# A change to a kernel

A Trainium2 kernel in Tile for eight cores. Each change is traced through the code before it is run; then its result is given, and at the end why.

## The inputs

From the reference program:

~~~python
kernel_name = 'mk_xattn_seq_d2_seqx_r2_0ebb34'
~~~

The reference program's inputs, by name, type and shape, before any split over the cores:

~~~text
x: bfloat16 [4, 2048, 512]
ctx_1024: bfloat16 [4, 77, 512]
L0_xattn_Wq: bfloat16 [512, 512]
L0_xattn_Wk: bfloat16 [512, 512]
L0_xattn_Wv: bfloat16 [512, 512]
L0_xattn_gamma_x: bfloat16 [512]
L0_xattn_beta_x: bfloat16 [512]
L0_xattn_gamma_f: bfloat16 [512]
L0_xattn_beta_f: bfloat16 [512]
L1_xattn_W_qkv: bfloat16 [1536, 512]
L1_xattn_b_qkv: bfloat16 [1536]
L1_xattn_W_o: bfloat16 [512, 512]
L1_xattn_b_o: bfloat16 [512]
L1_xattn_ln_gamma: bfloat16 [512]
L1_xattn_ln_beta: bfloat16 [512]
~~~

## The kernel

This version passes the check below.

~~~python
import numpy as np
import ml_dtypes
import concourse.bass as bass
import concourse.tile as tile
from concourse import mybir
from concourse.libnrt import (
    PhysicalAddress,
    get_dma_mask_from_physical,
    logical_to_physical_core_id,
)
BF = mybir.dt.bfloat16
F32 = mybir.dt.float32
AF = mybir.ActivationFunctionType
ALU = mybir.AluOpType
POOL = mybir.EngineType.Pool
SP = mybir.EngineType.SP
D = 512
NK = 77
SCALE = 1.0 / float(np.sqrt(32.0))
EPS = 1e-5
LO, HI = 2.0 ** -50, 2.0 ** 50
ORDER = """
    wu.13 cb xb.0 ca xa.0 xb.1 cl xl.0 cr ct.1 xr.0 pm.0 cn cte.1:a pme.0 xn.0 ct.0 qg.1:a qg.3 bq xb.2 cte.0 bqe
    xa.2 xb.3 tr.0.0 xl.2 tre.0.0 qg.2:a k.0 xa.3 qg.0 xr.2 xa.1 xl.3 v.0 xb.4 xn.2:p ke.0:a xb.5 xr.3 xl.1 p.0.0
    xa.4 ve.0:a xb.7 xa.5 xn.3 qc.0 xa.7 xb.6 pe.0.0 tr.0.3 ce.0 tre.0.3 tr.0.2 xr.1 xl.4 s.0.0 xl.7 xn.1:p xa.6
    vc.0:d tre.0.2:a p.0.3 e.0.0.1 e.0.0.0 p.0.2 pe.0.3:d xl.6 lw xr.4 xr.6 xr.7 xn.4:p tr.0.1 xn.6:a pe.0.2:d
    w.0.0.0 s.0.3 xl.5 tre.0.1 w.0.0.1 e.0.3.1 xn.7 pm.1 p.0.1 wr.0.0 pme.1 e.0.3.0 wn.0.0 k.1 xr.5 pe.0.1 td.3
    x1.0:p s.0.2 ke.1 w.0.3.0 e.0.2.0 xn.5:p w.0.3.1 ty.0 v.1 wr.0.3 e.0.2.1 wn.0.3 w.0.2.0 ve.1:a s.0.1 x1.3:p
    w.0.2.1 td.2 p.0.7 wr.0.2 e.0.1.1 wn.0.2 x1b.0 ty.3 p.1.0 e.0.1.0 x1.2 ty.2 pe.0.7 w.0.1.0 pe.1.0 qc.1 w.0.1.1
    ce.1 p.0.5 wr.0.1 vc.1 wn.0.1 s.1.0 x1.1 pe.0.5 p.1.3 e.1.0.1 ty.1 x1b.2 e.1.0.0 p.1.2 pe.1.3 x1b.3 s.0.5
    pe.1.2:d w.1.0.0 e.0.5.0 p.0.4 x1b.1 e.0.5.1 w.1.0.1 pe.0.4 p.1.1 wr.1.0 wn.1.0 s.1.3 pe.1.1:d yt.0 w.0.5.0
    e.1.3.1 w.0.5.1 p.0.6 wr.0.5 e.1.3.0 wn.0.5 x1.5 s.1.1 pe.0.6 w.1.3.0 ty.5 e.1.1.1 w.1.3.1 o.0 wr.1.3 e.1.1.0
    wn.1.3 s.0.6 oa.0 w.1.1.0 e.0.6.1 t2.3 ob.0 w.1.1.1 x1b.5 p.1.5 e.0.6.0 wr.1.1 og.0 wn.1.1 ol.0 t2e.3 s.1.2
    pe.1.5:d yt.1 w.0.6.0 or.0 e.1.2.1 w.0.6.1 on.0 o.3 wr.0.6 e.1.2.0 ga.0:p wn.0.6 s.1.5 oa.3 x1.6:p w.1.2.0
    e.1.5.0 w.1.2.1 ob.3 o.1 e.1.5.1 wr.1.2 | og.3 wn.1.2 gb.0:p ol.3 tr.1.6 oa.1 s.0.4 or.3 on.3:a w.1.5.0 tre.1.6
    x1b.6 w.1.5.1 t2.2 ob.1 e.0.4.0 p.1.6 t2e.2:d e.0.4.1 ga.3:p wr.1.5 og.1 wn.1.5 o.2 ol.1 pe.1.6 gb.3 or.1 on.1:a
    w.0.4.0 oa.2 t2.5 w.0.4.1 s.1.6 t2e.5 wr.0.4 ga.1:p ob.2 e.1.6.0 o.5 wn.0.4 e.1.6.1 gb.1:p og.2 x1.4 w.1.6.0
    ol.2 oa.5 tr.1.4 or.2 s.0.7 on.2:p tre.1.4:a ob.5 w.1.6.1 e.0.7.0 p.1.4 wr.1.6 og.5 wn.1.6 e.0.7.1 t2.6 ol.5
    x1b.4 pe.1.4 w.0.7.0 ga.2 w.0.7.1 t2e.6:d or.5 s.1.4 on.5:a wr.0.7 gb.2:p wn.0.7 o.6 e.1.4.0 x1.7 ga.5:p e.1.4.1
    tr.1.7 oa.6 w.1.4.0 tre.1.7:a w.1.4.1 ob.6 x1b.7 p.1.7 wr.1.4 og.6 wn.1.4 ol.6 fl.0 or.6 gb.5 pe.1.7 t2.4 on.6:a
    t2e.4:d s.1.7 o.4 e.1.7.0 ga.6 gb.6 e.1.7.1 w.1.7.0 oa.4 w.1.7.1 ob.4 wr.1.7 og.4 wn.1.7 fl.1 ol.4 or.4 on.4
    t2.7 fm t2e.7 ga.4 gb.4 o.7.0 o.7.1 oa.7.0 ob.7.0 oa.7.1 ob.7.1 og.7 on.7 ol.7 or.7 gb.7 gb.7.1
"""
def input_shard_spec():
    return {}
def kernel(tc, ins, outs):
    nc = tc.nc
    out = outs[0][:, :, :].flatten_outer_dims()
    x = ins["x"][:, :, :].flatten_outer_dims()
    ctx = ins["ctx_1024"][:, :, :].flatten_outer_dims()
    out_v = out[:, :].rearrange("(r p c) d -> c p r d", r=8, p=128)
    ident_np = np.eye(128, dtype=np.float32).astype(ml_dtypes.bfloat16)
    ident_d = nc.inline_tensor(ident_np, name="ident_c")
    from contextlib import ExitStack
    with ExitStack() as es, ExitStack() as es_main:
        const = es.enter_context(tc.tile_pool(name="const", bufs=1))
        wk = es_main.enter_context(tc.tile_pool(name="work", bufs=2))
        sm = es_main.enter_context(tc.tile_pool(name="small", bufs=4))
        ps_m = es_main.enter_context(tc.tile_pool(name="ps_m", bufs=2, space=bass.MemoryType.PSUM))
        ps_s = es_main.enter_context(tc.tile_pool(name="ps_s", bufs=1, space=bass.MemoryType.PSUM))
        ps_o = es_main.enter_context(tc.tile_pool(name="ps_o", bufs=1, space=bass.MemoryType.PSUM))
        def ctile(shape, name, dt=BF):
            return const.tile(shape, dt, name=name)
        ident = ctile([128, 128], "ident")
        ctx_sb = ctile([NK, D], "ctx_sb")
        prm = ctile([16, 128], "prm")
        prb = ctile([12, 128], "prb")
        A = [ctile([128, D + 2 * (t == 7)], f"A{t}") for t in range(8)]
        rows = [a[:, 0:D] for a in A]
        w0 = {n: ctile([128, 4, D], n) for n in ("Wk", "Wq", "Wv")}
        wqkvT = ctile([128, 4, 3 * D], "wqkvT")
        woT = ctile([128, 4, D], "woT")
        bo_b = ctile([128, D], "bo_b")
        wqg = ctile([128, 4, D], "wqg")
        warm = ctile([128, D], "warm")
        g_b = ctile([128, D], "g_b")
        b_b = ctile([128, D], "b_b")
        def wload(eng, n):
            eng.dma_start(out=w0[n][:], in_=ins["L0_xattn_" + n][:, :].rearrange("(j p) d -> p j d", p=128))
        wload(nc.sync, "Wq")
        pid = nc.sync.partition_id()
        xr = x[bass.ds(pid * 1024, 1024), :].rearrange("(p c) d -> p c d", p=128)
        def xload(c0, c1):
            for c in range(c0, c1):
                nc.sync.dma_start(out=rows[c], in_=xr[:, c, :])
        pid_a = nc.scalar.partition_id()
        nc.scalar.dma_start(out=ctx_sb[:], in_=ctx[bass.ds((pid_a // 2) * NK, NK), :])
        nc.scalar.dma_start(out=ident[:], in_=ident_d[:, :])
        vecs = [("L0_xattn_gamma_f", 8), ("L0_xattn_beta_f", 12), ("L0_xattn_gamma_x", 0), ("L0_xattn_beta_x", 4)]
        for n, k in vecs:
            nc.gpsimd.dma_start(out=prm[k:k + 4, :], in_=ins[n][:].rearrange("(j p) -> j p", p=128))
        nc.scalar.preload_act_table_set("natural_log_exp_and_others")
        xload(0, 1)
        xload(1, 2)
        wload(nc.sync, "Wk")
        xload(2, 4)
        wload(nc.sync, "Wv")
        nc.sync.dma_start(out=prb[:], in_=ins["L1_xattn_b_qkv"][:].rearrange("(j p) -> j p", p=128))
        bv_row = ctile([1, D], "bv_row")
        keys_row = ctile([1, 96], "keys_row")
        nc.gpsimd.memset(keys_row[:], 0.0)
        nc.gpsimd.memset(keys_row[:, 0:NK], 1.0)
        nc.sync.dma_start(out=bv_row[:], in_=ins["L1_xattn_b_qkv"][2 * D:3 * D].rearrange("(o d) -> o d", o=1))
        xload(4, 8)
        nc.sync.dma_start_transpose(out=wqkvT[:], in_=ins["L1_xattn_W_qkv"][:, :])
        eps_t = ctile([128, 1], "eps_t", F32)
        nc.vector.memset(eps_t[:], EPS)
        nc.vector.memset(warm[:], 0.0)
        recv = [ctile([128, 7, n], f"recv{k}") for k, n in enumerate([D] * 7 + [D // 2, D // 2 + 2])]
        nc.gpsimd.memset(recv[8][:, :, D // 2:], 1.0)
        cK = [ctile([128, 4, 96], f"cK{l}") for l in range(2)]
        kT = [ctile([128, 4, 128], f"kT{l}") for l in range(2)]
        vv = [ctile([128, 4, 3, 2, 33], f"vv{l}") for l in range(2)]
        for l in range(2):
            nc.gpsimd.memset(cK[l][:, :, NK:96], 0.0)
            nc.gpsimd.memset(kT[l][:, :, 64:128], 0.0)
            nc.gpsimd.memset(vv[l][:], 0.0)
            for u, blk, r0, r1 in ((0, 0, 0, NK), (0, 1, 96, 109), (1, 0, 0, 64), (1, 1, 64, 128), (2, 0, 0, 13),
                                    (2, 1, 32, 45), (2, 1, 64, 128)):
                nc.gpsimd.memset(vv[l][r0:r1, :, u, blk, 32], 1.0)
        def affine(eng, dst, src, g, b):
            if eng == "act":
                kw = {}
                if g is not None:
                    kw["scale"] = g
                if b is not None:
                    kw["bias"] = b
                nc.scalar.activation(out=dst, in_=src, func=AF.Identity if kw else AF.Copy, **kw)
            elif g is not None:
                nc.vector.tensor_scalar(out=dst, in0=src, scalar1=g, scalar2=b, op0=ALU.mult, op1=ALU.add)
            elif b is not None:
                nc.vector.tensor_scalar(out=dst, in0=src, scalar1=b, scalar2=None, op0=ALU.add)
            else:
                nc.vector.tensor_copy(out=dst, in_=src)
        prmT = ctile([128, 28], "prmT", F32)
        prmB = ctile([128, 28], "prmB")
        bqT = ctile([128, 4], "bqT")
        def col(k, j):
            return None if k is None else prmT[:, 4 * k + j:4 * k + j + 1]
        GX, BX, GF, BFc, BQ, BK, BV = range(7)
        def wsl(l, kind, j, c0, c1):
            if l == 0:
                return w0["W" + kind][:, j, c0:c1]
            o = {"q": 0, "k": D, "v": 2 * D}[kind]
            return wqkvT[:, j, o + c0:o + c1]
        fn = ctile([NK, D], "fn")
        rng = ctile([128, 280], "rng", F32)
        rden = rng[:, 0:256].rearrange("q (l c r g) -> q l c r g", l=2, c=8, r=4)
        ec = [rng[:, 256 + 12 * l:268 + 12 * l].rearrange("q (r u) -> q r u", r=4) for l in range(2)]
        V = {}
        def new(key, shape, dt=BF, pool=wk, bufs=2, tag=None):
            nm = tag or key.split()[0]
            V[key] = pool.tile(shape, dt, name=nm, tag=nm, bufs=bufs)
            return V[key]
        def eng(default):
            return {"a": "act", "d": "dve", "p": "pool", "": default}[V["eng"]]
        def vec(default):
            return {"dve": nc.vector, "pool": nc.gpsimd}[eng(default)]
        def mm(key, shape, dt=F32):
            V[key] = ps_m.tile(shape, dt, name="m_" + key.split()[0], tag="mm")
            return V[key]
        def ln_steps(pre, key, src, p):
            def bn():
                nc.vector.bn_stats(out=new(f"{pre}_st {key}", [p, 6], F32, sm, 8)[:], in_=src())
            def ag():
                nc.vector.bn_aggr(out=new(f"{pre}_mv {key}", [p, 2], F32, sm, 8)[:], in_=V[f"{pre}_st {key}"][:])
            def ln():
                nc.scalar.activation(out=new(f"{pre}_ln {key}", [p, 1], F32, sm, 8)[:],
                                     in_=V[f"{pre}_mv {key}"][:, 1:2], func=AF.Ln, bias=eps_t[:p, :], scale=1.0)
            def rs():
                nc.scalar.activation(out=new(f"{pre}_rs {key}", [p, 1], F32, sm, 8)[:],
                                     in_=V[f"{pre}_ln {key}"][:], func=AF.Exp, scale=-0.5)
            return bn, ag, ln, rs
        def ln_apply(pre, key, out, src):
            if eng("dve") == "act":
                mr = sm.tile([128, 2], F32, name="mr", bufs=4)
                rs = V[f"{pre}_rs {key}"][:, 0:1]
                nc.scalar.activation(out=mr[:, 0:1], in_=V[f"{pre}_mv {key}"][:, 0:1], func=AF.Identity, scale=rs)
                nc.scalar.activation(out=mr[:, 1:2], in_=mr[:, 0:1], func=AF.Identity, scale=-1.0)
                nc.scalar.activation(out=out, in_=src, func=AF.Identity, scale=rs, bias=mr[:, 1:2])
                return
            vec("dve").tensor_scalar(out=out, in0=src, scalar1=V[f"{pre}_mv {key}"][:, 0:1],
                                    scalar2=V[f"{pre}_rs {key}"][:, 0:1], op0=ALU.subtract, op1=ALU.mult)
        def warmup(n):
            for _ in range(n):
                w = ps_m.tile([128, 512], F32, name="warm_ps", tag="mm")
                nc.tensor.matmul(w[:], warm[:, 0:128], warm[:], start=True, stop=True)
        def pm(k):
            src, n = ((prm, 16), (prb, 12))[k]
            nc.tensor.transpose(mm(f"pp {k}", [128, 16], BF)[:, 0:n], src[:], ident[0:n, 0:n])
        def pme(k):
            n = (16, 12)[k]
            nc.vector.tensor_copy(out=prmT[:, 16 * k:16 * k + n], in_=V[f"pp {k}"][:, 0:n])
            nc.vector.tensor_copy(out=prmB[:, 16 * k:16 * k + n], in_=V[f"pp {k}"][:, 0:n])
        def qg(j):
            affine(eng("dve"), wqg[:, j, :], w0["Wq"][:, j, :], col(GX, j), None if eng("dve") == "act" else 0.0)
        def bq():
            pb = mm("pb", [128, 4])
            for g in range(4):
                for j in range(4):
                    nc.tensor.matmul(pb[:, g:g + 1], w0["Wq"][:, j, g * 128:g * 128 + 128],
                                     prmB[:, 4 * BX + j:4 * BX + j + 1], start=(j == 0), stop=(j == 3))
        def bqe():
            nc.vector.tensor_copy(out=bqT[:], in_=V["pb"][:])
        def qc(l):
            b = bqT if l == 0 else prmB[:, 4 * BQ:4 * BQ + 4]
            V["qc", l] = score(kT[l], b[:].unsqueeze(2), 1)
        def ce(l):
            nc.scalar.activation(out=ec[l], in_=V["qc", l][:, :, 0:3, 0], func=AF.Exp, scale=SCALE)
        def vc(l):
            f = vv[l][:].rearrange("q r u b e -> q (r u) (b e)")
            vec("pool").tensor_tensor(out=f, in0=f, in1=ec[l].rearrange("q r u -> q (r u)").unsqueeze(2)
                                    .broadcast_to([128, 12, 66]), op=ALU.mult)
        cb, ca, cl, cr = ln_steps("c", "0", lambda: ctx_sb[:], NK)
        def cn():
            ln_apply("c", "0", fn[:], ctx_sb[:])
        def ct(l):
            pt = mm(f"pt {l}", [128, 4, NK + 1], BF)
            for j in range(4):
                nc.tensor.transpose(pt[:, j, 0:NK], (fn, ctx_sb)[l][:, j * 128:(j + 1) * 128], ident[0:NK, 0:NK])
        def cte(l):
            pt = V[f"pt {l}"]
            if l == 0:
                for j in range(4):
                    affine(eng("act"), cK[l][:, j, 0:NK], pt[:, j, 0:NK], col(GF, j), col(BFc, j))
            else:
                affine(eng("dve"), cK[l][:, :, 0:NK], pt[:, :, 0:NK], None, None)
        def k(l):
            pk = mm(f"pk {l}", [128, 4, NK])
            for g in range(4):
                for j in range(4):
                    nc.tensor.matmul(pk[:, g, :], wsl(l, "k", j, g * 128, g * 128 + 128), cK[l][:, j, 0:NK],
                                     start=(j == 0), stop=(j == 3))
        def ke(l):
            pk = V[f"pk {l}"][:].rearrange("q (a b) n -> q b a n", b=2)
            kk = kT[l][:].rearrange("q (a b) n -> q b a n", b=2)
            for b, d0, s0, n in ((0, 0, 0, NK), (1, 0, 0, 64), (1, 96, 64, NK - 64)):
                dst, src = kk[:, b, :, d0:d0 + n], pk[:, b, :, s0:s0 + n]
                if l == 0:
                    affine(eng("dve"), dst, src, None, None)
                else:
                    bk = prmT[:, 4 * BK:4 * BK + 4].rearrange("q (a b) -> q b a", b=2)[:, b, :]
                    nc.vector.tensor_tensor(out=dst, in0=src, in1=bk.unsqueeze(2).broadcast_to([128, 2, n]), op=ALU.add)
        def v(l):
            pv = mm(f"pv {l}", [96, 512])
            for j in range(4):
                nc.tensor.matmul(pv[:], cK[l][:, j, :], wsl(l, "v", j, 0, D), start=(j == 0), stop=(j == 3 and l == 0))
            if l == 1:
                nc.tensor.matmul(pv[:], keys_row[:], bv_row[:], start=False, stop=True)
        def ve(l):
            pv = V[f"pv {l}"]
            for g, u, blk, d0, s0, n in ((0, 0, 0, 0, 0, 96), (3, 2, 1, 64, 0, 64), (3, 2, 1, 32, 64, 32), (1, 1, 0, 0, 0, 64),
                                         (2, 1, 1, 64, 0, 64), (1, 0, 1, 96, 64, 32), (2, 2, 0, 0, 64, 32)):
                affine(eng("dve"), vv[l][d0:d0 + n, :, u, blk, 0:32],
                       pv[s0:s0 + n, 128 * g:128 * g + 128].rearrange("q (r e) -> q r e", r=4), None, None)
        xs = [ln_steps("x", str(t), lambda t=t: rows[t], 128) for t in range(8)]
        def xb(t):
            xs[t][0]()
        def xa(t):
            xs[t][1]()
        def xl(t):
            xs[t][2]()
        def xr_(t):
            xs[t][3]()
        def xn(t):
            if t < 4:
                dst = new(f"xn {t}", [128, D], bufs=5)[:]
            else:
                c = t // 2
                d = V[f"xh {c}"] if f"xh {c}" in V else new(f"xh {c}", [128, 2, D])
                dst = d[:, t % 2, :]
            ln_apply("x", str(t), dst, rows[t])
        def td(c):
            nc.sync.dma_start_transpose(out=new(f"TD {c}", [128, 8, 128])[:],
                                        in_=V[f"xh {c}"][:].rearrange("p t d -> p (t d)"))
        def ty(t):
            nc.sync.dma_start_transpose(out=new(f"T1 {t}", [128, 4, 128], bufs=5)[:], in_=rows[t])
        def yt(t):
            nc.sync.dma_start_transpose(out=new(f"T2 {t}", [128, 4, 128], bufs=4)[:], in_=V[f"y1 {t}"][:])
        def lw():
            nc.sync.dma_start_transpose(out=woT[:], in_=ins["L1_xattn_W_o"][:, :])
            for t, n in ((bo_b, "L1_xattn_b_o"), (g_b, "L1_xattn_ln_gamma"), (b_b, "L1_xattn_ln_beta")):
                nc.sync.dma_start(out=t[:], in_=ins[n][:].partition_broadcast(128))
        def tr(l, t):
            pt = mm(f"ptr{l} {t}", [128, 4, 128], BF)
            src = V[f"xn {t}"] if l == 0 else rows[t]
            for j in range(4):
                nc.tensor.transpose(pt[:, j, :], src[:, j * 128:(j + 1) * 128], ident[:])
        def tre(l, t):
            pt, dst = V[f"ptr{l} {t}"], new(f"T{l} {t}", [128, 4, 128], bufs=5)
            affine(eng("dve"), dst[:], pt[:], None, None)
        def p(l, t):
            pq = mm(f"pq{l} {t}", [128, 4, 128])
            td_ = V.get(f"TD {t // 2}") if l == 0 else None
            for g in range(4):
                for j in range(4):
                    src = td_[:, 4 * (t % 2) + j, :] if td_ is not None else V[f"T{l} {t}"][:, j, :]
                    w = wqg[:, j, g * 128:g * 128 + 128] if l == 0 else wsl(1, "q", j, g * 128, g * 128 + 128)
                    nc.tensor.matmul(pq[:, g, :], w, src,
                                     start=(j == 0), stop=(j == 3))
        def pe(l, t):
            pq, qT = V[f"pq{l} {t}"], new(f"qT{l} {t}", [128, 4, 128], bufs=5)
            affine(eng("act"), qT[:], pq[:], None, None)
        def score(kk, q, m):
            ss = ps_s.tile([128, 4, 4, 128], F32, name="s")
            for g, u, d0, k0 in ((0, 0, 0, 0), (2, 1, 64, 0), (1, 1, 0, 0), (3, 2, 64, 0),
                                 (2, 2, 0, 64), (0, 0, 64, 64), (3, 2, 0, 64), (1, 0, 64, 64)):
                tail, second = k0 > 0, g % 2 == 1
                for r in range(4):
                    rr = slice(32 * r, 32 * r + 32)
                    nc.tensor.matmul(ss[d0:d0 + 64, r, u, 0:m], kk[rr, g, k0:k0 + 64], q[rr, g, :],
                                     start=not (tail and second), stop=second or not tail,
                                     tile_position=(32 * r, d0), skip_group_check=True)
            return ss
        def s(l, t):
            V["s", l, t] = score(kT[l], V[f"qT{l} {t}"], 128)
        def e(l, t, h):
            nc.scalar.activation(out=new(f"P{h} {l} {t}", [128, 2, 3, 128], bufs=5)[:],
                                 in_=V["s", l, t][:, 2 * h:2 * h + 2, 0:3, :], func=AF.Exp, scale=SCALE)
        def w(l, t, h):
            if h == 0:
                V["o", l, t] = ps_o.tile([128, 4, 256], F32, name="o")
            for i in range(2):
                r = 2 * h + i
                P = V[f"P{h} {l} {t}"]
                o = V["o", l, t][:, r, 0:132]
                for u, g0 in ((0, 0), (2, 2), (1, 1)):
                    nc.tensor.matmul(o[:, 33 * g0:33 * g0 + 66], P[:, i, u, :],
                                     vv[l][:, r, u, :, :].rearrange("q g e -> q (g e)"),
                                     start=u == 0, stop=u == 1, skip_group_check=True)
        def heads(o):
            return o[:, :, 0:132].rearrange("q r (g e) -> q r g e", g=4)
        def wr(l, t):
            nc.vector.reciprocal(out=rden[:, l, t, :, :], in_=heads(V["o", l, t])[:, :, :, 32])
        def wn(l, t):
            y = new(f"y{l} {t}", [128, D], bufs=5)
            nc.vector.tensor_tensor(out=y[:].rearrange("q (g r e) -> q r g e", g=4, r=4),
                                    in0=heads(V["o", l, t])[:, :, :, 0:32],
                                    in1=rden[:, l, t, :, :].unsqueeze(3).broadcast_to([128, 4, 4, 32]), op=ALU.mult)
        def x1(t):
            vec("dve").tensor_tensor(out=rows[t], in0=V[f"y0 {t}"][:], in1=rows[t], op=ALU.add)
        def x1b(t):
            nc.gpsimd.tensor_tensor(out=rows[t], in0=rows[t], in1=bo_b[:], op=ALU.add)
        def t2(t):
            pt = mm(f"pt2 {t}", [128, 4, 128], BF)
            for j in range(4):
                nc.tensor.transpose(pt[:, j, :], V[f"y1 {t}"][:, j * 128:(j + 1) * 128], ident[:])
        def t2e(t):
            dst = new(f"T2 {t}", [128, 4, 128], bufs=4)
            affine(eng("act"), dst[:], V[f"pt2 {t}"][:], None, None)
        def half(part):
            return slice(0, D) if part is None else slice(D // 2 * part, D // 2 * part + D // 2)
        def o(t, part=None):
            cs = half(part)
            po = mm(f"po {t} {part}", [128, cs.stop - cs.start])
            for j in range(4):
                nc.tensor.matmul(po[:], V[f"T2 {t}"][:, j, :], woT[:, j, cs], start=(j == 0), stop=(j == 3))
        def oa(t, part=None):
            cs = half(part)
            nc.vector.tensor_tensor(out=A[t][:, cs], in0=V[f"po {t} {part}"][:], in1=A[t][:, cs], op=ALU.add)
        fs = [ln_steps("f", str(t), lambda t=t: rows[t], 128) for t in range(8)]
        def ob(t, part=None):
            if part is None:
                fs[t][0]()
                return
            if part == 0:
                new("f_st2", [128, 2, 6], F32, sm, 1)
            nc.vector.bn_stats(out=V["f_st2"][:, part, :], in_=A[t][:, half(part)])
        def og(t):
            if t < 7:
                fs[t][1]()
            else:
                nc.vector.bn_aggr(out=new(f"f_mv {t}", [128, 2], F32, sm, 8)[:], in_=V["f_st2"][:])
        def ol(t):
            fs[t][2]()
        def or_(t):
            fs[t][3]()
        def on(t):
            if t < 7:
                ln_apply("f", str(t), rows[t], rows[t])
            else:
                nc.vector.scalar_tensor_tensor(out=rows[t], in0=rows[t], scalar=V[f"f_mv {t}"][:, 0:1], in1=g_b[:],
                                               op0=ALU.subtract, op1=ALU.mult)
        def ga(t):
            vec("dve").tensor_tensor(out=rows[t], in0=rows[t], in1=g_b[:], op=ALU.mult)
        def gb(t, part=0):
            if t < 7:
                cs = slice(0, D)
                vec("dve").tensor_tensor(out=rows[t], in0=rows[t], in1=b_b[:], op=ALU.add)
            else:
                cs = slice(D // 2 * part, D // 2 * part + D // 2)
                nc.vector.scalar_tensor_tensor(out=A[t][:, cs], in0=A[t][:, cs], scalar=V[f"f_rs {t}"][:, 0:1],
                                               in1=b_b[:, cs], op0=ALU.mult, op1=ALU.add)
            deliver(V["cc"], t + part, t, cs)
        ge, le = ctile([128, 280], "ge"), ctile([128, 280], "le")
        nc.gpsimd.memset(A[7][:, D:], 1.0)
        def fl(part):
            flat = rng
            cs = (slice(0, 240), slice(240, 280))[part]
            nc.gpsimd.tensor_scalar(out=ge[:, cs], in0=flat[:, cs], scalar1=LO, scalar2=None, op0=ALU.is_ge)
            nc.gpsimd.tensor_scalar(out=le[:, cs], in0=flat[:, cs], scalar1=HI, scalar2=None, op0=ALU.is_le)
            nc.gpsimd.tensor_tensor(out=le[:, cs], in0=le[:, cs], in1=ge[:, cs], op=ALU.mult)
        def fm():
            nc.vector.tensor_reduce(out=A[7][:, D:D + 1], in_=le[:], axis=mybir.AxisListType.X, op=ALU.min)
        def fallback():
            with tc.tile_pool(name="fb", bufs=1) as fp, tc.tile_pool(name="fb2", bufs=2) as fq, \
                    tc.tile_pool(name="fb_ps", bufs=2, space=bass.MemoryType.PSUM) as pp, tc.For_i(0, 64, 1) as i:
                def tl(shape, name, dt=BF):
                    return fp.tile(shape, dt, name="fb_" + name)
                def ps(shape, dt=F32):
                    return pp.tile(shape, dt, name="fb_ps_" + dt.name)
                def normalize(dst, src, n):
                    st = tl([n, 6], f"st{n}", F32)
                    mv = tl([n, 1, 2], f"mv{n}", F32)
                    ln = tl([n, 1], f"ln{n}", F32)
                    nc.vector.bn_stats(out=st[:], in_=src[:])
                    nc.vector.bn_aggr(out=mv[:, 0, :], in_=st[:])
                    nc.scalar.activation(out=ln[:], in_=mv[:, :, 1], func=AF.Ln, bias=eps_t[:n, :], scale=1.0)
                    nc.scalar.activation(out=ln[:], in_=ln[:], func=AF.Exp, scale=-0.5)
                    nc.vector.tensor_scalar(out=dst[:], in0=src[:], scalar1=mv[:, 0, 0:1], scalar2=ln[:, 0:1],
                                            op0=ALU.subtract, op1=ALU.mult)
                def tr(src, n, name, g=None, b=None):
                    pt = ps([128, 4, 128], BF)
                    dst = tl([128, 4, n], name)
                    for j in range(4):
                        nc.tensor.transpose(pt[:, j, 0:n], src[:, j * 128:(j + 1) * 128], ident[0:n, 0:n])
                        affine("dve", dst[:, j, :], pt[:, j, 0:n], col(g, j), col(b, j))
                    return dst
                def dims(l, kind, srcT, n, b):
                    pq = ps([128, 4, 128])
                    dst = tl([128, 4, n], "d" + kind)
                    for g in range(4):
                        for j in range(4):
                            nc.tensor.matmul(pq[:, g, 0:n], wsl(l, kind, j, g * 128, g * 128 + 128), srcT[:, j, :],
                                             start=(j == 0), stop=(j == 3))
                        affine("dve", dst[:, g, :], pq[:, g, 0:n], None, col(b, g))
                    return dst
                def attend(l, xT, cT):
                    qT = dims(l, "q", xT, 128, BQ if l else None)
                    kk = dims(l, "k", cT, NK, BK if l else None)
                    pv = ps([128, 512])
                    for j in range(4):
                        nc.tensor.matmul(pv[0:NK, :], cT[:, j, :], wsl(l, "v", j, 0, D), start=(j == 0), stop=(j == 3))
                    v = tl([NK, D], "v")
                    nc.vector.tensor_copy(out=v[:], in_=pv[0:NK, :])
                    y = tl([128, D], "y")
                    for h in range(16):
                        g, r = divmod(h, 4)
                        rows = slice(32 * r, 32 * r + 32)
                        s = ps([128, 512])
                        nc.tensor.matmul(s[:, 0:NK], qT[rows, g, :], kk[rows, g, :], start=True, stop=True,
                                         tile_position=(32 * r, 0))
                        m = fq.tile([128, 3], F32, name="fb_m")
                        nc.vector.tensor_reduce(out=m[:, 0:1], in_=s[:, 0:NK], axis=mybir.AxisListType.X, op=ALU.max)
                        nc.vector.tensor_scalar(out=m[:, 0:1], in0=m[:, 0:1], scalar1=-SCALE, scalar2=None, op0=ALU.mult)
                        p = fq.tile([128, NK], BF, name="fb_p")
                        nc.scalar.activation(out=p[:], in_=s[:, 0:NK], func=AF.Exp, bias=m[:, 0:1], scale=SCALE)
                        nc.vector.tensor_reduce(out=m[:, 1:2], in_=p[:], axis=mybir.AxisListType.X, op=ALU.add)
                        nc.vector.reciprocal(out=m[:, 2:3], in_=m[:, 1:2])
                        pt = ps([128, 4, 128], BF)
                        nc.tensor.transpose(pt[0:NK, 0, :], p[:], ident[:])
                        pT = fq.tile([NK, 128], BF, name="fb_pT")
                        nc.vector.tensor_copy(out=pT[:], in_=pt[0:NK, 0, :])
                        o = ps([128, 512])
                        nc.tensor.matmul(o[:, 0:32], pT[:], v[:, 32 * h:32 * h + 32], start=True, stop=True)
                        nc.vector.tensor_scalar(out=y[:, 32 * h:32 * h + 32], in0=o[:, 0:32], scalar1=m[:, 2:3],
                                                scalar2=None, op0=ALU.mult)
                    return y
                xt, ct = tl([128, D], "x"), tl([NK, D], "c")
                nc.sync.dma_start(out=xt[:], in_=x[bass.ds(i * 128, 128), :])
                nc.sync.dma_start(out=ct[:], in_=ctx[bass.ds((i // 16) * NK, NK), :])
                xn, cn = tl([128, D], "xn"), tl([NK, D], "cn")
                normalize(xn, xt, 128)
                normalize(cn, ct, NK)
                y = attend(0, tr(xn, 128, "xT", GX, BX), tr(cn, NK, "cT", GF, BFc))
                x1 = tl([128, D], "x1")
                nc.vector.tensor_tensor(out=x1[:], in0=y[:], in1=xt[:], op=ALU.add)
                y = attend(1, tr(x1, 128, "xT"), tr(ct, NK, "cT"))
                yT = tr(y, 128, "xT", None, BV)
                po = ps([128, 512])
                for j in range(4):
                    nc.tensor.matmul(po[:], yT[:, j, :], woT[:, j, :], start=(j == 0), stop=(j == 3))
                xf = tl([128, D], "xf")
                nc.vector.tensor_tensor(out=xf[:], in0=x1[:], in1=bo_b[:], op=ALU.add)
                nc.vector.tensor_tensor(out=xf[:], in0=po[:], in1=xf[:], op=ALU.add)
                normalize(xn, xf, 128)
                nc.vector.tensor_tensor(out=xn[:], in0=xn[:], in1=g_b[:], op=ALU.mult)
                nc.vector.tensor_tensor(out=xn[:], in0=xn[:], in1=b_b[:], op=ALU.add)
                nc.sync.dma_start(out=out[bass.ds(i * 128, 128), :], in_=xn[:])
        def deliver(cc, k, t, cs):
            n = cs.stop - cs.start
            f = A[t][:, cs.start:cs.start + recv[k].shape[2]]
            nc.sync.dma_start(out=out_v[t, :, 0, cs], in_=A[t][:, cs])
            for arm in tc.SwitchCoreId([POOL, SP], n=256):
                rank = arm.logical % 8
                base = arm.logical - rank
                node = arm.node_id_4 & 1
                phys = [logical_to_physical_core_id(base + r, node, trn_type="TRN2") for r in range(8)]
                dst = PhysicalAddress.from_phys(phys[0])
                masks = [get_dma_mask_from_physical(phys[r], phys[0]) for r in range(8)]
                if rank == 0:
                    cc.wait_entry_barrier(synchronizes=[recv[k][:]])
                    cc.wait_inc(cc.sems[k], sum(bin(m).count("1") for m in masks[1:]), acquire=[recv[k][:]])
                    nc.sync.dma_start(out=out_v[t, :, 1:8, cs], in_=recv[k][:, :, 0:n])
                else:
                    cc.remote_dma(recv[k][:, rank - 1, :], f, remote_sem=cc.sems[k], pid=dst.pnc,
                                  routing_id=dst.rid, dma_engine_mask=masks[rank])
        STEP = dict(wu=warmup, pm=pm, pme=pme, cb=cb, ca=ca, cl=cl, cr=cr, cn=cn, ct=ct, cte=cte, k=k, ke=ke, v=v, ve=ve,
                    xb=xb, xa=xa, xl=xl, xr=xr_, xn=xn, td=td, qg=qg, bq=bq, bqe=bqe, qc=qc, ce=ce, vc=vc, ty=ty, yt=yt, lw=lw, tr=tr, tre=tre, p=p, pe=pe, s=s, e=e, w=w,
                    wr=wr, wn=wn, x1=x1, x1b=x1b, t2=t2, t2e=t2e, o=o, oa=oa, ob=ob, og=og, ol=ol, on=on, ga=ga, fm=fm,
                    gb=gb, fl=fl)
        STEP["or"] = or_
        def run(order):
            for tok in order.split():
                call, _, V["eng"] = tok.partition(":")
                name, *args = call.split(".")
                STEP[name](*map(int, args))
        MAN = {mybir.EngineType.PE, mybir.EngineType.Activation, mybir.EngineType.DVE, SP, POOL}
        first, second = ORDER.split("|")
        with tc.manual_schedule(engines=MAN):
            run(first)
            with tc.collective(replica_groups=[list(range(8))], shared_outs=[r[:] for r in recv], sems=9) as cc:
                V["cc"] = cc
                run(second)
        fl8 = ctile([128, 8], "fl8")
        okall = ctile([128, 1], "okall")
        one = ctile([128, 1], "one")
        cnt = ctile([1, 1], "cnt", mybir.dt.int32)
        nc.vector.memset(one[:], 1.0)
        nc.vector.tensor_copy(out=fl8[:, 1:8], in_=recv[8][:, :, D // 2])
        nc.vector.tensor_copy(out=fl8[:, 0:1], in_=A[7][:, D:D + 1])
        nc.vector.tensor_reduce(out=okall[:], in_=fl8[:], axis=mybir.AxisListType.X, op=ALU.min)
        pc = ps_m.tile([1, 1], F32, name="pc", tag="mm")
        nc.tensor.matmul(pc[:], okall[:], one[:], start=True, stop=True)
        nc.vector.tensor_copy(out=cnt[:], in_=pc[:])
        n_ok = nc.values_load(cnt[0:1, 0:1], min_val=0, max_val=128)
        es_main.close()
        with tc.If(n_ok < 128):
            fallback()
~~~

## The check

Each version is built for the chip and then run in the instruction-level simulator with its race detector on. The run must end, and the outputs must be finite and agree with the reference within bounds. A version can fail by a data race, a semaphore race, a deadlock, NaN or inf, wrong values, a read of memory that it has not written, or a refusal by the build. The simulator fills memory that was never written with NaN and refuses most reads of bytes that still belong to an earlier tile. Tile gives a tile its slot at its first write; tiles of one tag take their slots in the order in which the code first writes them, while other ready work may be reordered; a deadlock over slots is found when the kernel is built.

## Change 1, to the kernel above

~~~diff
--- before.py
+++ after.py
@@ -20,26 +20,26 @@
 EPS = 1e-5
 LO, HI = 2.0 ** -50, 2.0 ** 50
 ORDER = """
-    wu.13 cb xb.0 ca xa.0 xb.1 cl xl.0 cr ct.1 xr.0 pm.0 cn cte.1:a pme.0 xn.0 ct.0 qg.1:a qg.3 bq xb.2 cte.0 bqe
-    xa.2 xb.3 tr.0.0 xl.2 tre.0.0 qg.2:a k.0 xa.3 qg.0 xr.2 xa.1 xl.3 v.0 xb.4 xn.2:p ke.0:a xb.5 xr.3 xl.1 p.0.0
-    xa.4 ve.0:a xb.7 xa.5 xn.3 qc.0 xa.7 xb.6 pe.0.0 tr.0.3 ce.0 tre.0.3 tr.0.2 xr.1 xl.4 s.0.0 xl.7 xn.1:p xa.6
-    vc.0:d tre.0.2:a p.0.3 e.0.0.1 e.0.0.0 p.0.2 pe.0.3:d xl.6 lw xr.4 xr.6 xr.7 xn.4:p tr.0.1 xn.6:a pe.0.2:d
-    w.0.0.0 s.0.3 xl.5 tre.0.1 w.0.0.1 e.0.3.1 xn.7 pm.1 p.0.1 wr.0.0 pme.1 e.0.3.0 wn.0.0 k.1 xr.5 pe.0.1 td.3
-    x1.0:p s.0.2 ke.1 w.0.3.0 e.0.2.0 xn.5:p w.0.3.1 ty.0 v.1 wr.0.3 e.0.2.1 wn.0.3 w.0.2.0 ve.1:a s.0.1 x1.3:p
-    w.0.2.1 td.2 p.0.7 wr.0.2 e.0.1.1 wn.0.2 x1b.0 ty.3 p.1.0 e.0.1.0 x1.2 ty.2 pe.0.7 w.0.1.0 pe.1.0 qc.1 w.0.1.1
-    ce.1 p.0.5 wr.0.1 vc.1 wn.0.1 s.1.0 x1.1 pe.0.5 p.1.3 e.1.0.1 ty.1 x1b.2 e.1.0.0 p.1.2 pe.1.3 x1b.3 s.0.5
-    pe.1.2:d w.1.0.0 e.0.5.0 p.0.4 x1b.1 e.0.5.1 w.1.0.1 pe.0.4 p.1.1 wr.1.0 wn.1.0 s.1.3 pe.1.1:d yt.0 w.0.5.0
-    e.1.3.1 w.0.5.1 p.0.6 wr.0.5 e.1.3.0 wn.0.5 x1.5 s.1.1 pe.0.6 w.1.3.0 ty.5 e.1.1.1 w.1.3.1 o.0 wr.1.3 e.1.1.0
-    wn.1.3 s.0.6 oa.0 w.1.1.0 e.0.6.1 t2.3 ob.0 w.1.1.1 x1b.5 p.1.5 e.0.6.0 wr.1.1 og.0 wn.1.1 ol.0 t2e.3 s.1.2
-    pe.1.5:d yt.1 w.0.6.0 or.0 e.1.2.1 w.0.6.1 on.0 o.3 wr.0.6 e.1.2.0 ga.0:p wn.0.6 s.1.5 oa.3 x1.6:p w.1.2.0
-    e.1.5.0 w.1.2.1 ob.3 o.1 e.1.5.1 wr.1.2 | og.3 wn.1.2 gb.0:p ol.3 tr.1.6 oa.1 s.0.4 or.3 on.3:a w.1.5.0 tre.1.6
-    x1b.6 w.1.5.1 t2.2 ob.1 e.0.4.0 p.1.6 t2e.2:d e.0.4.1 ga.3:p wr.1.5 og.1 wn.1.5 o.2 ol.1 pe.1.6 gb.3 or.1 on.1:a
-    w.0.4.0 oa.2 t2.5 w.0.4.1 s.1.6 t2e.5 wr.0.4 ga.1:p ob.2 e.1.6.0 o.5 wn.0.4 e.1.6.1 gb.1:p og.2 x1.4 w.1.6.0
-    ol.2 oa.5 tr.1.4 or.2 s.0.7 on.2:p tre.1.4:a ob.5 w.1.6.1 e.0.7.0 p.1.4 wr.1.6 og.5 wn.1.6 e.0.7.1 t2.6 ol.5
-    x1b.4 pe.1.4 w.0.7.0 ga.2 w.0.7.1 t2e.6:d or.5 s.1.4 on.5:a wr.0.7 gb.2:p wn.0.7 o.6 e.1.4.0 x1.7 ga.5:p e.1.4.1
-    tr.1.7 oa.6 w.1.4.0 tre.1.7:a w.1.4.1 ob.6 x1b.7 p.1.7 wr.1.4 og.6 wn.1.4 ol.6 fl.0 or.6 gb.5 pe.1.7 t2.4 on.6:a
-    t2e.4:d s.1.7 o.4 e.1.7.0 ga.6 gb.6 e.1.7.1 w.1.7.0 oa.4 w.1.7.1 ob.4 wr.1.7 og.4 wn.1.7 fl.1 ol.4 or.4 on.4
-    t2.7 fm t2e.7 ga.4 gb.4 o.7.0 o.7.1 oa.7.0 ob.7.0 oa.7.1 ob.7.1 og.7 on.7 ol.7 or.7 gb.7 gb.7.1
+    wu.13 cb xb.0 ca xa.0 xb.1 xr.0 pm.0 ct.1 xa.1 cr:p pme.0 xn.0:p cte.1 qg.3:a bq cn qg.1 qg.0:a qg.2 ct.0 bqe
+    xb.3 cte.0 xb.2 xr.1:p tr.0.0 xn.1:p xa.3 xa.2 k.0 tre.0.0:a xb.4 xr.3 p.0.0 ke.0:a xb.5 xa.4 xn.3:p xa.5 xb.6
+    xr.4 v.0 xr.5 xb.7 pe.0.0 qc.0 xa.6 xa.7 xn.4 ve.0:a pm.1 pme.1 xn.5:p tr.0.3 ce.0 tre.0.3 tr.0.1 xr.6 s.0.0
+    tre.0.1:a p.0.3 e.0.0.0 xr.2:p vc.0 td.2 xn.2 e.0.0.1 p.0.1 pe.0.3:d xn.6:a lw tr.0.2 pe.0.1 s.0.3 w.0.0.0
+    tre.0.2:a w.0.0.1 e.0.3.0 k.1 wr.0.0 wn.0.0 e.0.3.1 p.0.4 ke.1 xr.7 x1.0 s.0.1 xn.7:a pe.0.4:d w.0.3.0 ty.0
+    w.0.3.1 e.0.1.0 v.1 td.3 wr.0.3 wn.0.3 e.0.1.1 x1.3:p w.0.1.0 ve.1:a qc.1 w.0.1.1 p.0.2 wr.0.1 x1b.0 wn.0.1 ty.3
+    ce.1 s.0.4 pe.0.2:d x1.1:p p.1.0 e.0.4.0 e.0.4.1 vc.1 w.0.4.0 ty.1 pe.1.0:d p.0.7 s.0.2 pe.0.7 x1b.3 w.0.4.1
+    e.0.2.1 p.1.3 wr.0.4 wn.0.4 e.0.2.0 x1b.1 p.1.1 x1.4 pe.1.3 s.1.0 pe.1.1:d w.0.2.0 e.1.0.1 tr.1.4 w.0.2.1 x1b.4
+    p.0.5 e.1.0.0 wr.0.2 wn.0.2 tre.1.4:a s.1.1 x1.2 pe.0.5 w.1.0.0 e.1.1.1 ty.2 p.1.4 e.1.1.0 w.1.0.1 p.0.6 pe.1.4
+    wr.1.0 wn.1.0 s.0.5 pe.0.6:d yt.0 x1b.2 w.1.1.0 e.0.5.1 w.1.1.1 p.1.2 wr.1.1 e.0.5.0 wn.1.1 s.1.4 pe.1.2:d yt.1
+    w.0.5.0 e.1.4.0 w.0.5.1 o.0 wr.0.5 e.1.4.1 wn.0.5 x1.5 s.1.2 oa.0 w.1.4.0 ty.5 e.1.2.1 w.1.4.1 o.1 ob.0 e.1.2.0
+    wr.1.4 og.0 wn.1.4 or.0:p s.0.6 on.0:p oa.1 e.0.6.0 w.1.2.0 t2.4 ob.1 w.1.2.1 e.0.6.1 p.1.5 wr.1.2 og.1 t2e.4
+    wn.1.2 or.1:p | s.1.3 on.1 pe.1.5 x1b.5 w.0.6.0 ga.0 e.1.3.0 w.0.6.1 ga.1 o.4 wr.0.6 gb.0 e.1.3.1 gb.1:p wn.0.6
+    t2.2 s.1.5 oa.4 t2e.2 x1.6:p w.1.3.0 e.1.5.1 w.1.3.1 ob.4 o.2 e.1.5.0 wr.1.3 og.4 wn.1.3 or.4:p tr.1.6 on.4:p
+    s.0.7 oa.2 tre.1.6:a w.1.5.0 e.0.7.0 w.1.5.1 ob.2 p.1.6 wr.1.5 e.0.7.1 og.2 wn.1.5 or.2:p t2.3 x1b.6 pe.1.6 ga.4
+    w.0.7.0 t2e.3:d w.0.7.1 on.2:a s.1.6 gb.4 o.3 wr.0.7 e.1.6.1 ga.2 wn.0.7 gb.2:p e.1.6.0 t2.5 oa.3 t2e.5 w.1.6.0
+    x1.7:p w.1.6.1 ob.3 o.5 wr.1.6 og.3 wn.1.6 fl.0 or.3 tr.1.7 oa.5 tre.1.7:a on.3 t2.6 ob.5 p.1.7 t2e.6 ga.3 x1b.7
+    og.5 gb.3 o.6 or.5 pe.1.7 on.5 ga.5 s.1.7 oa.6 gb.5:p e.1.7.0 ob.6 e.1.7.1 w.1.7.0 og.6 wr.1.7.0 or.6:p w.1.7.1
+    wn.1.7.0 on.6:a wr.1.7.1 wn.1.7.1 fl.1 ga.6 t2.7 gb.6 t2e.7 fm o.7.0 o.7.1 oa.7.0 ob.7.0 oa.7.1 ob.7.1 og.7 on.7
+    or.7 gb.7 gb.7.1
 """
 def input_shard_spec():
     return {}
@@ -164,13 +164,16 @@
                 nc.vector.bn_stats(out=new(f"{pre}_st {key}", [p, 6], F32, sm, 8)[:], in_=src())
             def ag():
                 nc.vector.bn_aggr(out=new(f"{pre}_mv {key}", [p, 2], F32, sm, 8)[:], in_=V[f"{pre}_st {key}"][:])
-            def ln():
-                nc.scalar.activation(out=new(f"{pre}_ln {key}", [p, 1], F32, sm, 8)[:],
-                                     in_=V[f"{pre}_mv {key}"][:, 1:2], func=AF.Ln, bias=eps_t[:p, :], scale=1.0)
             def rs():
-                nc.scalar.activation(out=new(f"{pre}_rs {key}", [p, 1], F32, sm, 8)[:],
-                                     in_=V[f"{pre}_ln {key}"][:], func=AF.Exp, scale=-0.5)
-            return bn, ag, ln, rs
+                dst = new(f"{pre}_rs {key}", [p, 1], F32, sm, 8)[:]
+                var = V[f"{pre}_mv {key}"][:, 1:2]
+                if eng("act") == "pool":
+                    nc.gpsimd.tensor_scalar(out=dst, in0=var, scalar1=EPS, scalar2=-0.5, op0=ALU.add, op1=ALU.pow)
+                else:
+                    lv = new(f"{pre}_ln {key}", [p, 1], F32, sm, 8)[:]
+                    nc.scalar.activation(out=lv, in_=var, func=AF.Ln, bias=eps_t[:p, :], scale=1.0)
+                    nc.scalar.activation(out=dst, in_=lv, func=AF.Exp, scale=-0.5)
+            return bn, ag, rs
         def ln_apply(pre, key, out, src):
             if eng("dve") == "act":
                 mr = sm.tile([128, 2], F32, name="mr", bufs=4)
@@ -211,7 +214,7 @@
             f = vv[l][:].rearrange("q r u b e -> q (r u) (b e)")
             vec("pool").tensor_tensor(out=f, in0=f, in1=ec[l].rearrange("q r u -> q (r u)").unsqueeze(2)
                                     .broadcast_to([128, 12, 66]), op=ALU.mult)
-        cb, ca, cl, cr = ln_steps("c", "0", lambda: ctx_sb[:], NK)
+        cb, ca, cr = ln_steps("c", "0", lambda: ctx_sb[:], NK)
         def cn():
             ln_apply("c", "0", fn[:], ctx_sb[:])
         def ct(l):
@@ -258,10 +261,8 @@
             xs[t][0]()
         def xa(t):
             xs[t][1]()
-        def xl(t):
+        def xr_(t):
             xs[t][2]()
-        def xr_(t):
-            xs[t][3]()
         def xn(t):
             if t < 4:
                 dst = new(f"xn {t}", [128, D], bufs=5)[:]
@@ -330,13 +331,16 @@
                                      start=u == 0, stop=u == 1, skip_group_check=True)
         def heads(o):
             return o[:, :, 0:132].rearrange("q r (g e) -> q r g e", g=4)
-        def wr(l, t):
-            nc.vector.reciprocal(out=rden[:, l, t, :, :], in_=heads(V["o", l, t])[:, :, :, 32])
-        def wn(l, t):
-            y = new(f"y{l} {t}", [128, D], bufs=5)
-            nc.vector.tensor_tensor(out=y[:].rearrange("q (g r e) -> q r g e", g=4, r=4),
-                                    in0=heads(V["o", l, t])[:, :, :, 0:32],
-                                    in1=rden[:, l, t, :, :].unsqueeze(3).broadcast_to([128, 4, 4, 32]), op=ALU.mult)
+        def rs4(h):
+            return slice(0, 4) if h is None else slice(2 * h, 2 * h + 2)
+        def wr(l, t, h=None):
+            nc.vector.reciprocal(out=rden[:, l, t, rs4(h), :], in_=heads(V["o", l, t])[:, rs4(h), :, 32])
+        def wn(l, t, h=None):
+            y = V[f"y{l} {t}"] if h == 1 else new(f"y{l} {t}", [128, D], bufs=5)
+            n = 4 if h is None else 2
+            nc.vector.tensor_tensor(out=y[:].rearrange("q (g r e) -> q r g e", g=4, r=4)[:, rs4(h), :, :],
+                                    in0=heads(V["o", l, t])[:, rs4(h), :, 0:32],
+                                    in1=rden[:, l, t, rs4(h), :].unsqueeze(3).broadcast_to([128, n, 4, 32]), op=ALU.mult)
         def x1(t):
             vec("dve").tensor_tensor(out=rows[t], in0=V[f"y0 {t}"][:], in1=rows[t], op=ALU.add)
         def x1b(t):
@@ -371,10 +375,8 @@
                 fs[t][1]()
             else:
                 nc.vector.bn_aggr(out=new(f"f_mv {t}", [128, 2], F32, sm, 8)[:], in_=V["f_st2"][:])
-        def ol(t):
+        def or_(t):
             fs[t][2]()
-        def or_(t):
-            fs[t][3]()
         def on(t):
             if t < 7:
                 ln_apply("f", str(t), rows[t], rows[t])
@@ -505,9 +507,9 @@
                 else:
                     cc.remote_dma(recv[k][:, rank - 1, :], f, remote_sem=cc.sems[k], pid=dst.pnc,
                                   routing_id=dst.rid, dma_engine_mask=masks[rank])
-        STEP = dict(wu=warmup, pm=pm, pme=pme, cb=cb, ca=ca, cl=cl, cr=cr, cn=cn, ct=ct, cte=cte, k=k, ke=ke, v=v, ve=ve,
-                    xb=xb, xa=xa, xl=xl, xr=xr_, xn=xn, td=td, qg=qg, bq=bq, bqe=bqe, qc=qc, ce=ce, vc=vc, ty=ty, yt=yt, lw=lw, tr=tr, tre=tre, p=p, pe=pe, s=s, e=e, w=w,
-                    wr=wr, wn=wn, x1=x1, x1b=x1b, t2=t2, t2e=t2e, o=o, oa=oa, ob=ob, og=og, ol=ol, on=on, ga=ga, fm=fm,
+        STEP = dict(wu=warmup, pm=pm, pme=pme, cb=cb, ca=ca, cr=cr, cn=cn, ct=ct, cte=cte, k=k, ke=ke, v=v, ve=ve,
+                    xb=xb, xa=xa, xr=xr_, xn=xn, td=td, qg=qg, bq=bq, bqe=bqe, qc=qc, ce=ce, vc=vc, ty=ty, yt=yt, lw=lw, tr=tr, tre=tre, p=p, pe=pe, s=s, e=e, w=w,
+                    wr=wr, wn=wn, x1=x1, x1b=x1b, t2=t2, t2e=t2e, o=o, oa=oa, ob=ob, og=og, on=on, ga=ga, fm=fm,
                     gb=gb, fl=fl)
         STEP["or"] = or_
         def run(order):
~~~

### Trace

1. The diff in order.
- `ORDER` is replaced. This affects which writes come first under the tags `mm`, `s`, `o`, `T0`, `T1`, `T2`, `qT0`, `qT1`, `P0`, `P1`, `y0` and `y1`, and the delivery order.
- `ln_steps` merges `ln` and `rs`. It returns three steps and gains a Pool branch using `ALU.add` and `ALU.pow`.
- The `cb, ca, cr` unpacking, `xr_` and `or_` move to index 2; `xl` and `ol` vanish.
- `wr` and `wn` take an optional half `h`, selecting `rden`, the PSUM tile `o` and `y`.
- `STEP` drops `cl`, `xl` and `ol`.

2. Can a token miss its function? The new string has no `cl`, `xl` or `ol`. `wr.1.7.0` becomes `wr(1, 7, 0)`, which the new signature takes. `cr:p`, `xr.1:p` and `or.0:p` set `V["eng"]` to `p`, which `eng("act")` maps to `pool`. A bare `or.7` gives `act`. The names close.

3. Is the Pool branch legal and fully written? `nc.gpsimd.tensor_scalar(out=dst, in0=var, scalar1=EPS, scalar2=-0.5, op0=ALU.add, op1=ALU.pow)` reads a `[p,1]` fp32 column of `_mv` in SBUF and writes `_rs` in SBUF, so no PSUM operand reaches GpSimd. The variance is nonnegative and EPS is 1e-5, so the base is positive and the result is 1/sqrt(var+eps), the same value as exp(-0.5 ln). The Trainium skill does not say which ALU operations GpSimd takes; no printed rule forbids `pow`, and this stays a small residue. On the ACT branch `_ln` is written immediately before it is read.

4. Are the statistics written before use? For c: `cb`, `ca`, `cr:p`, then `cn`, then `ct.0`. For x: 0 runs `xb.0 xa.0 xr.0 xn.0:p`; 1 runs `xb.1 xa.1 xr.1:p xn.1:p`; 2 runs `xb.2 xa.2 xr.2:p xn.2`; 7 runs `xb.7 xa.7 xr.7 xn.7:a`. Rows 3 to 6 keep the same sequence. `td.2` follows `xn.4` and `xn.5`; `td.3` follows `xn.6` and `xn.7`; `p.0.4` comes after `td.2` and `p.0.7` after `td.3`. `x_st`, `x_mv` and `x_rs` have 8 buffers for 8 tiles. No early read.

5. Could the two `mm` slots lock? First trips: `pm.0`, `ct.1`, then `pme.0` and `cte.1` free both before `bq` and `ct.0`; `bqe` and `cte.0` free those before `tr.0.0` and `k.0`. `tre.0.0` precedes `p.0.0`, `ke.0` precedes `v.0`. Middle: `p.0.3`, `p.0.1`, `pe.0.3`, `tr.0.2`, `pe.0.1`; later `p.1.3`, `p.1.1`, `pe.1.3`, `pe.1.1`, `tr.1.4`, `p.0.5`, `tre.1.4`, `pe.0.5`, `p.1.4`, `p.0.6`, `pe.1.4`, `pe.0.6`, `p.1.2`. Late: `o.3`, `t2.5`, `oa.3`, `t2e.5`, `o.5`, `tr.1.7`, `oa.5`, `tre.1.7`, `t2.6`, `p.1.7`, `t2e.6`, `o.6`, `pe.1.7`, `oa.6`, `t2.7`, `t2e.7`, `o.7.0`, `o.7.1`. Two are live at most, and each release precedes the third first write.

6. The single `s` slot: `qc.0 ce.0`, `s.0.0` with both `e`, `s.0.3`, `s.0.1`, `qc.1 ce.1`, `s.0.4`, `s.0.2`, `s.1.0`, `s.1.1`, `s.0.5`, `s.1.4`, `s.1.2`, `s.0.6`, `s.1.3`, `s.1.5`, `s.0.7`, `s.1.6`, `s.1.7`. Each pair of exponentials stands before the next score, reversed pairs such as `e.0.2.1 … e.0.2.0` included. Every score follows its `pe`. The slot moves on.

7. The single `o` slot: each `w.l.t.0` follows the previous tile's `wn`; for instance `wn.0.2` precedes `w.1.0.0`, and `wn.1.6` precedes `w.1.7.0`. `ve.0:a`, `ce.0`, `vc.0` come before `w.0.0.0`; `ve.1:a`, `ce.1`, `vc.1` come before `w.1.0.0`.

8. Does the split for tile 7 collide in PSUM? `[128, 4, 256]` fp32 is 4096 bytes per partition, two banks: r 0 and 1 occupy 2048 bytes in the first, r 2 and 3 the second. `w.1.7.0` fills the first; `wr.1.7.0` reads it while `w.1.7.1` writes the second. The Trainium skill on PSUM finds different banks run clean. Each `start` clears bits only in its own bank, where the earlier r is complete. The split closes.

9. Split shapes: `rden[:, 1, 7, 0:2, :]` is [128,2,4], matching `heads(...)[:, 0:2, :, 32]`. `wn` uses [128,2,4,32] for output, input and broadcast. Part 0 makes `y1 7`; part 1 reuses it; both precede `t2.7`, so all 512 columns are written.

10. Other rotating tags. `T1` is written 0, 3, 1, 4, 2, 5, 6, 7 with 5 buffers: `ty.5` takes slot 0 after `p.1.0`, `tre.1.6` slot 1 after `p.1.3`. `T2`: 0, 1, 4, 2, 3, 5, 6, 7 with 4: `t2e.3` follows `o.0`, and `t2e.5` follows `o.1`. `qT1`: `pe.1.6` takes the slot of 1, after `s.1.1`. `y1`: 1.5 reuses the slot of 0, after `yt.0`; 1.7 that of 4, after `t2.4`. `P0` and `P1` lag little against 5. No cycle.

11. Could a row change before its layer-1 copy is taken? `ty.0` precedes `x1b.0`, `ty.3` `x1b.3`, `ty.1` `x1b.1`, `ty.2` `x1b.2`, `ty.5` `x1b.5`; `tr.1.4`, `tr.1.6`, `tr.1.7` precede their `x1b`. Each `x1` precedes the copy, each `x1b` precedes `oa`. `lw` precedes all `x1b`. Values hold.

12. The tail: `fl.0` covers columns 0:240, all reciprocals but l=1, t=7 at 240:256. All fifteen others precede it, `wr.1.6` last. `fl.1` covers 240:280 after `wr.1.7.1`; `fm` then writes the flag before `gb.7.1` sends it. For rows 0 to 6, `ob og or on ga gb` stay in order; row 7 runs `on.7`, `or.7`, `gb.7`.

13. Collective: every `gb` stands after `|`, so `V["cc"]` exists. Semaphores and `recv` are indexed by `t + part`, so delivering 4 before 2 mixes no counts. Only rank 0 waits for payloads, and senders do not wait on its later work. The last DMA transposes, `ty.5` and `yt.1`, remain before `|`.

14. Nothing found fails. The riskiest new access is `wr.1.7.0` reading PSUM beside `w.1.7.1`, closed by the two-bank layout `[128, 4, 256]` with r 0:2 against 2:4. The Pool `pow` is the remaining doubt. The forecast is a pass.

Verdict before the run: it passes the check (chance of passing: 88 in 100).

### Result

The version was refused by the build.

~~~text
AssertionError: tensor_scalar on nc.gpsimd: op0=add and op1=pow must each be one of bypass, add, subtract, mult, max, min, is_equal, is_gt, is_ge, is_le, is_lt, the Pool engine's TENSOR_SCALAR op set (neuron-cc: NCC_IXCG966 "Instruction engine check failed (Pool)"; a bit-vector op pair is a Vector-engine-only form there, NCC_IBIR766). not_equal and the bit-vector ops run on nc.vector.tensor_scalar; divide, pow, mod and abs_max on neither engine's tensor_scalar
~~~

## Trying a fix

The message refuses `tensor_scalar` on `nc.gpsimd` with `op0=add` and `op1=pow`: add is in Pool's listed set, pow is not. The only such line is the new Pool branch of `rs`, with `op0=ALU.add, op1=ALU.pow`. `run` sets `V["eng"]` to `p` for `cr:p`, so `eng("act")` gives `pool` and the branch is built there first; `xr.1:p`, `xr.3:p`, `xr.2:p`, `or.0:p` and others would meet it too. The trace's step 3 took it as legal. A repair can supply 1/sqrt(var+EPS) without pow. Moving the instruction to `nc.vector` cannot help, since the message bars pow on both engines. The change's own Ln and Exp pair computes the value, so `rs` should always take it; the merged step, the new order and the split of tile 7 stay.

~~~diff
--- before.py
+++ after.py
@@ -168,10 +168,7 @@
                 dst = new(f"{pre}_rs {key}", [p, 1], F32, sm, 8)[:]
                 var = V[f"{pre}_mv {key}"][:, 1:2]
-                if eng("act") == "pool":
-                    nc.gpsimd.tensor_scalar(out=dst, in0=var, scalar1=EPS, scalar2=-0.5, op0=ALU.add, op1=ALU.pow)
-                else:
-                    lv = new(f"{pre}_ln {key}", [p, 1], F32, sm, 8)[:]
-                    nc.scalar.activation(out=lv, in_=var, func=AF.Ln, bias=eps_t[:p, :], scale=1.0)
-                    nc.scalar.activation(out=dst, in_=lv, func=AF.Exp, scale=-0.5)
+                lv = new(f"{pre}_ln {key}", [p, 1], F32, sm, 8)[:]
+                nc.scalar.activation(out=lv, in_=var, func=AF.Ln, bias=eps_t[:p, :], scale=1.0)
+                nc.scalar.activation(out=dst, in_=lv, func=AF.Exp, scale=-0.5)
             return bn, ag, rs
         def ln_apply(pre, key, out, src):
~~~

No pow remains, and the activation pair is the one the passing kernel used. Each `_mv` is written before its `cr`, `xr` or `or` token, and each `_rs` before its normalization, so moving the work to ScalarE makes no backward wait. The `_ln` tags return to 8 buffers each, as before, for at most 8 tiles. The refusal may have hidden a fault in the new order or in the tile 7 halves, but slots, row updates and flag columns recount cleanly. Chance of passing: 90 in 100.

The patched version passed the check.

The run confirms that removing the Pool power cures the fault for the check; the patched version was not run on a chip. It adds no order beyond what the Ln and Exp pair needs. It gives up one part of the change, the inverse root on GpSimd: a `:p` on `cr`, `xr` or `or` now has no effect. Those suffixes could be dropped. The fix's list of tokens that would meet the branch is wrong in one place: the new `ORDER` has a bare `xr.3`, not `xr.3:p`, so that token takes the Ln and Exp pair in either version. The new order and the tile 7 halves stay.

## Why change 1 failed

The rule that decides the case comes from the build's message: each operation of a Pool `tensor_scalar` is tested against that engine's set by itself, so one allowed operation does not carry the other. Before the change these lines were safe because `ln` and `rs` took the inverse root through `AF.Ln` and `AF.Exp` on ScalarE, whatever the suffix of the token.

On a chip. The build refuses this version, so no program exists and nothing reaches a chip.

The trace in hindsight. Step 3 went wrong. It checked the operands' memory and the arithmetic of the failing line, then closed with "no printed rule forbids `pow`", which made silence into permission. The kernel before the change gave a warning: its Pool `tensor_scalar` calls use only `ALU.is_ge` and `ALU.is_le` in `fl`, and `ALU.subtract` with `ALU.mult` in `ln_apply`; `ALU.pow` occurs nowhere in it.

So the operation was untried there and deserved more than the small residue of step 3. Step 14 still named it as the remaining doubt, which was the right place to look, yet gave the tile 7 split as the riskiest access. The patched version keeps that split and passed. Step 3's remark that no PSUM operand reaches GpSimd there is correct.

To carry over. When a change moves a computation to Pool's `tensor_scalar`, check each of `op0` and `op1` against that engine's `tensor_scalar` op set; `pow` is outside it, and an operation that the kernel has never used on that engine is a doubt to weigh in the forecast.
